# A change to a kernel

A Trainium2 kernel in Tile. Each change is traced through the code before it is run; then its result is given, and at the end why.

## The inputs

From the reference program:

~~~python
kernel_name = 'mk_gnn_preln_d1_gnn_r8_da88e5'
~~~

The reference program's inputs, by name, type and shape:

~~~text
x: float32 [12500, 128]
src: int32 [412500]
dst: int32 [412500]
edge_attr_64: float32 [412500, 64]
L0_gnn_Wn: float32 [128, 128]
L0_gnn_bn: float32 [128]
L0_gnn_Wq: float32 [128, 128]
L0_gnn_bq: float32 [128]
L0_gnn_Wk: float32 [128, 128]
L0_gnn_bk: float32 [128]
L0_gnn_Wv: float32 [128, 128]
L0_gnn_bv: float32 [128]
L0_gnn_We: float32 [64, 128]
L0_gnn_be: float32 [128]
L0_gnn_A1: float32 [384, 128]
L0_gnn_b1: float32 [128]
L0_gnn_A2: float32 [128, 8]
L0_gnn_b2: float32 [8]
L0_gnn_gamma: float32 [128]
L0_gnn_beta: float32 [128]
~~~

## The kernel

This version passes the check below. Parts that the changes do not touch are left out, as marked.

~~~python
from contextlib import ExitStack
from itertools import chain
import concourse.bass as bass
import concourse.tile as tile
from concourse import mybir
from concourse.bass import ds, ts
from concourse.masks import make_identity
from concourse._compat import with_exitstack
FP = mybir.dt.float32
BF = mybir.dt.bfloat16
F16 = mybir.dt.float16
I32 = mybir.dt.int32
U8 = mybir.dt.uint8
AF = mybir.ActivationFunctionType
ALU = mybir.AluOpType
AX = mybir.AxisListType
ET = mybir.EngineType
PSUM = bass.MemoryType.PSUM
DRAM = bass.MemoryType.DRAM
P = 128
D = 128
DE = 64
H = 8
EPS = 1e-5
SLOPE = 0.2
SUPER = 8
WIN = 42
QUAD = 4
UNIT = (2, 3, 4)
RING = 70
RROWS = 16
UNIT_TILES = 14
LANES = 8
QBLOCKS = 10
TABS = 3
OUT = 128
STR = 5
DIG = 10
PIECE = 100
ROW = 2 * D + 1
MARK = 2048.0
MAGIC = float(3 << 22)
NGRP = 4
AHEAD_GRP = 6
NB = 4
FIRST = 1
BEHIND = 3
AHEAD = 115
LEAD = 4
SURE = 3.75
CHUNKS = ((95, 7), (73, 7), (68, 6), (57, 5), (46, 4), (37, 3), (27, 3))
BECAUSE = "worked out within these bounds on the chip"
def _ceil(a, b):
    return -(-a // b)
def interleave(*jobs):
    jobs = [[g, max(n, 1), 0] for g, n in jobs]
    while jobs:
        job = min(jobs, key=lambda j: (j[2] + 0.5) / j[1])
        try:
            next(job[0])
            job[2] += 1
        except StopIteration:
            jobs.remove(job)
def some_steps(job, n):
    for _ in range(n):
        next(job, None)
        yield
class Later:
    def __init__(self):
        self.now = 0
        self.todo = {}
    def after(self, steps, job):
        self.todo.setdefault(self.now + steps, []).append(job)
    def step(self):
        self.now += 1
        for job in self.todo.pop(self.now, []):
            job()
    def rest(self):
        while self.todo:
            self.step()
            yield
@with_exitstack
def kernel_body(ctx: ExitStack, tc: tile.TileContext, n_edges, x, src, dst, ea, w_nv, w_qt, w_kt,
                    w_et, a1, a2, rows, cols, b2, out):
    nc = tc.nc
    NP = x.shape[0]
    NTN = NP // P
    NT = src.shape[1]
    NG = NT // SUPER
    NBIN = DIG * DIG
    assert NTN <= NBIN <= OUT and 2 * 5 * DIG <= NBIN and NG <= 512 and NP >= WIN
    chunks = []
    g0 = 0
    whole = sum(n for n, _ in CHUNKS)
    for i, (n, _) in enumerate(CHUNKS):
        n = NG - g0 if i == len(CHUNKS) - 1 else max(1, round(NG * n / whole))
        chunks.append((g0, n))
        g0 += n
    NC = len(chunks)
    means = [(min((g0 + n) * SUPER * P, n_edges) - g0 * SUPER * P) / NTN for g0, n in chunks]
    tiles_of = []
    for c in reversed(range(NC)):
        mean = sum(means[c:])
        needed = mean + SURE * mean ** 0.5 - P * sum(tiles_of)
        tiles_of.insert(0, max(_ceil(int(needed) + 1, P), CHUNKS[c][1]))
    chunks = [(g0, n, t, NTN * t) for (g0, n), t in zip(chunks, tiles_of)]
    unit_of = [max(u for u in UNIT if u == UNIT[0] or u * t <= UNIT_TILES) for t in tiles_of]
    units_in = [_ceil(NTN, u) for u in unit_of]
    sizes = [max(t for _, _, _, t in chunks[c::TABS]) * P for c in range(TABS)]
    assert all(chunks[c][3] * P == sizes[c] for c in range(TABS)) and all(u in UNIT for u in unit_of)
    base_of = [sum(sizes[:c % TABS]) for c in range(NC)]
    most_cols = max(n for _, n, _, _ in chunks) * SUPER
    spare = sum(sizes)
    assert all((n * SUPER) % (8 * STR) in (0, *range(LANES, 8 * STR)) for _, n, _, _ in chunks)
    from_slot = []
    carried = 0
    for c in range(TABS):
        mean = means[c] + carried
        carried = max(0, mean - tiles_of[c] * P)
        from_slot.append(min(tiles_of[c] * P, 8 * int((mean - SURE * mean ** 0.5) / 8)))
        assert 0 <= tiles_of[c] * P - from_slot[c] <= 2 * P
    room = [from_slot[c] if c < TABS else tiles_of[c] * P for c in range(NC)]
    most_tiles = max(u * t for u, t in zip(unit_of, tiles_of))
    NU = max(units_in)
    def quads_of(ct, nb):
        apart = [(s * ct + a, s * ct + min(a + QUAD, ct)) for s in range(nb) for a in range(0, ct, QUAD)]
        whole = [(a, min(a + QUAD, nb * ct)) for a in range(0, nb * ct, QUAD)]
        return apart if len(apart) == len(whole) else whole
    units = []
    start = 0
    for c, (_, _, ct, _) in enumerate(chunks):
# ... lines 132 to 137 left out
        for u in range(units_in[c]):
            nb = min(un, NTN - u * un)
            units.append({"c": c, "u": u, "b": u * un, "nb": nb, "ct": ct, "n": nb * ct, "quads": quads_of(ct, nb),
                          "nq": nq, "lag": lag, "start": start})
            start += nq
    first_unit = [sum(units_in[:c]) for c in range(NC)]
    const = ctx.enter_context(tc.tile_pool(name="const", bufs=1))
    keep = ctx.enter_context(tc.tile_pool(name="keep", bufs=1))
    dram = ctx.enter_context(tc.tile_pool(name="dram", bufs=1, space=DRAM))
    hn_tab = dram.tile([NP, D], FP, name="hn_tab")
    q_tab = dram.tile([NP, 3 * D], BF, name="q_tab")
    kv_tab = dram.tile([NP, 6 * D], BF, name="kv_tab")
    off_d = dram.tile([NT, P], U8, name="off_d")
    pl_d = dram.tile([4 * most_tiles, P], U8, name="pl_d")
    qrow_d = dram.tile([P, NT], I32, name="qrow_d")
    flag_d = dram.tile([P, NT], FP, name="flag_d")
    tab = dram.tile([spare + 8 * STR * P, ROW], FP, name="tab")
    late = ctx.enter_context(tc.tile_pool(name="late", bufs=1))
# ... lines 156 to 159 left out
    def wait_for(ins, other, reason):
        tc.add_manual_dep(ins, other.name, mybir.DependencyInfo(mybir.DependencyClass.Sync, mybir.DependencyReason.DATA),
                          reason=reason)
    def clear_ends(c):
        size = chunks[c][2] * P
        k = size - from_slot[c]
        for b in range(NTN if k > 0 else 0):
            at = base_of[c] + (b + 1) * size
            i = nc.sync.dma_start(out=tab[at - k:at, :].rearrange("(p j) r -> p (j r)", j=2), in_=blank[0:k // 2, :])
            for other in chain(*sent[:c]):
                tc.declare_no_dep(i.ins, other, reason="edges of the chunks before take no slot that is zeroed")
            ends_of[c].append(i.ins)
            yield
    ident = const.tile([P, P], FP, name="ident")
    make_identity(nc, ident)
    ident_b = const.tile([P, P], BF, name="ident_b")
    nc.vector.tensor_copy(ident_b, ident)
    minus_b = const.tile([P, P], BF, name="minus_b")
    nc.vector.tensor_scalar(minus_b, ident, -1.0, None, op0=ALU.mult)
    ones = const.tile([P, P], FP, name="ones")
    nc.vector.memset(ones, 1.0)
    scratch = ExitStack()
    once = scratch.enter_context(tc.tile_pool(name="once", bufs=1))
    first = once.tile([P, P], FP, name="first")
    nc.gpsimd.memset(first, 1.0)
    nc.gpsimd.affine_select(out=first, in_=first, compare_op=ALU.is_gt, fill=0.0, base=0,
                            pattern=[[1, P]], channel_multiplier=-1)
    nc.vector.scalar_tensor_tensor(first, ident, MARK, first, op0=ALU.mult, op1=ALU.add)
    first_b = const.tile([P, P], F16, name="first_b")
    nc.vector.tensor_copy(first_b, first)
    rest_b = const.tile([P, P], F16, name="rest_b")
    nc.vector.tensor_sub(rest_b, ones, first)
    def iota(name, n, base, step, mult, kind=FP, p=P, pattern=None):
        i = once.tile([p, n], I32, name=name + "_i")
        nc.gpsimd.iota(i, pattern=pattern or [[step, n]], base=base, channel_multiplier=mult)
        f = const.tile([p, n], kind, name=name)
        nc.vector.tensor_copy(f, i)
        return f
    slot_of = [iota(f"slot_of{c}", ct, 0, 1, ct) for c, (_, _, ct, _) in enumerate(chunks)]
    filled = [late.tile([P, NTN], FP, name=f"filled{c}") for c in range(3)]
    carry = [late.tile([P, NTN], FP, name=f"carry{c}") for c in range(2)]
    hole = late.tile([P, 8], FP, name="hole")
    hole_i = late.tile([P, 8], I32, name="hole_i")
    zeros = late.tile([P, ROW], FP, name="zeros")
    nc.vector.memset(zeros, 0.0)
    shift_of = [late.tile([P, 1], FP, name=f"shift_of{c}") for c in range(2)]
    iota_f = iota("iota_f", P, 1, 1, 0)
    bins_f = iota("bins_f", NBIN, 0, 1, 0)
    bins_b = const.tile([P, NBIN, STR], BF, name="bins_b")
    nc.vector.tensor_copy(bins_b, bins_f.unsqueeze(2).to_broadcast([P, NBIN, STR]))
    edge_f = iota("edge_f", 8 * STR, 0, P, 1)
    part1 = iota("part1", 1, 1, 0, 1)
    row_f = iota("row_f", 1, 0, 0, 1, p=STR * DIG)
    tens_f = iota("tens_f", DIG, 0, STR, 0, p=STR * DIG)
    rows_in = const.tile([STR * DIG, DIG], FP, name="rows_in")
    nc.vector.tensor_scalar(tens_f, tens_f, row_f, None, op0=ALU.subtract)
    nc.vector.tensor_scalar(rows_in, tens_f, 0.0, None, op0=ALU.is_le)
    nc.vector.scalar_tensor_tensor(rows_in, tens_f, -float(STR), rows_in, op0=ALU.is_gt, op1=ALU.mult)
    same = const.tile([STR * DIG, STR], FP, name="same")
    first_row = once.tile([STR * DIG, 1], FP, name="first_row")
# ... lines 220 to 222 left out
    third = const.tile([P, 1], FP, name="third")
# ... lines 224 to 228 left out
    a2_sb = const.tile([P, 32], FP, name="a2_sb")
    nc.vector.memset(a2_sb, 0.0)
    nc.scalar.dma_start(out=a2_sb[:, :H], in_=a2)
    b2_col = const.tile([P, 1], FP, name="b2_col")
# ... lines 233 to 236 left out
    w_ea = const.tile([P, 2, D], FP, name="w_ea")
    pools = [ctx.enter_context(tc.tile_pool(name="count", bufs=2)), ctx.enter_context(tc.tile_pool(name="plan", bufs=1)),
             ctx.enter_context(tc.tile_pool(name="ps_c", bufs=1, space=PSUM))]
    beside = []
    def pools_of(c):
        return beside if c == 1 else pools
    ps_t = ctx.enter_context(tc.tile_pool(name="ps_t", bufs=1, space=PSUM))
    t_bank = ps_t.tile([P, 512], FP, name="t_bank")
    with tc.tile_pool(name="bias_row", bufs=1) as bp:
        b2_row = bp.tile([1, 4, 32], FP, name="b2_row")
# ... lines 247 to 254 left out
    beta3 = const.tile([3, D], BF, name="beta3")
# ... lines 256 to 258 left out
    place1 = keep.tile([P, NT], U8, name="place1")
    block = keep.tile([P, NT], U8, name="block")
    base_i = keep.tile([1, NG], I32, name="base_i")
    trips = keep.tile([1, NC + 1], I32, name="trips")
    left = keep.tile([P, 1], FP, name="left")
    nc.vector.memset(left, 0.0)
    t_end = n_edges // P
    live = keep.tile([P, NT - t_end + 1], FP, name="live")
    slots = {}
    bounds = {}
    def index(c):
        g0, n, _, _ = chunks[c]
        t0, m = g0 * SUPER, n * SUPER
        raw_src, raw_dst = (xp.tile([P, most_cols], I32, name=name)[:, :m] for name in ("raw_src", "raw_dst"))
# ... lines 273 to 275 left out
        whole, f, offset = (xp.tile([P, most_cols + STR], FP, name=name)[:, :m] for name in ("whole", "f", "offset"))
# ... lines 277 to 284 left out
        head = xp.tile([1, NG], FP, name="head")
# ... lines 286 to 293 left out
        nc.vector.scalar_tensor_tensor(raw_src, f, float(P), whole, op0=ALU.mult, op1=ALU.add)
        inside = xp.tile([P, most_cols + STR], FP, name="whole")[:, :m]
# ... lines 296 to 298 left out
        nc.vector.scalar_tensor_tensor(inside, offset, float(WIN), inside, op0=ALU.is_lt, op1=ALU.mult)
# ... lines 300 to 309 left out
        for k, at in enumerate(range(0, m, QUAD * P)):
# ... lines 311 to 315 left out
            off_t = xp.tile([P, QUAD, P], U8, name=f"off_t{k % 2}")
# ... lines 317 to 325 left out
    def index_steps(c):
        return 12 + 2 * _ceil(chunks[c][1] * SUPER, QUAD * P)
    def whole_run():
        if t_end < NT:
            e_i = xp.tile([P, NT - t_end], I32, name="e_i")
            nc.gpsimd.iota(e_i, pattern=[[P, NT - t_end]], base=t_end * P, channel_multiplier=1)
            nc.vector.tensor_scalar(live[:, :NT - t_end], e_i, float(n_edges), None, op0=ALU.is_lt)
        bound_i = xp.tile([1, NG], I32, name="bound_i")
        nc.gpsimd.iota(bound_i, pattern=[[AHEAD, NG]], base=FIRST * NB * P - BEHIND * AHEAD - WIN, channel_multiplier=0)
        bounds["all"] = xp.tile([1, NG], FP, name="bound")
        nc.vector.tensor_scalar(bounds["all"], bound_i, float(NP - WIN), None, op0=ALU.min)
# ... lines 337 to 339 left out
    def count(c):
        g0, n, _, _ = chunks[c]
        cp, ip, ps_c = pools_of(c)
        hist = ps_c.tile([P, 512], FP, name="run")
# ... lines 344 to 348 left out
        for p0 in range(first_tile, last_tile, piece):
            w = min(piece, last_tile - p0)
            deep = ip.tile([P, piece], FP, name="f" if c == 0 else "deep")
            nc.vector.tensor_scalar(deep[:, :w], block[:, p0:p0 + w], 0.5, 1.0 / DIG, op0=ALU.add, op1=ALU.mult)
            nc.vector.tensor_scalar(deep[:, :w], deep[:, :w], -0.5, None, op0=ALU.add)
            nc.vector.tensor_scalar(deep[:, :w], deep[:, :w], MAGIC, None, op0=ALU.add)
            hi = cp.tile([P, piece], BF, name="hi")
# ... lines 356 to 358 left out
            lo = ip.tile([P, piece], BF, name="lo")
            if w % STR:
                nc.vector.memset(lo[:, w:], -1.0)
            nc.vector.scalar_tensor_tensor(lo[:, :w], hi[:, :w], -float(DIG), block[:, p0:p0 + w],
                                           op0=ALU.mult, op1=ALU.add)
            for t0 in range(0, w, wide):
                groups = _ceil(min(wide, w - t0), STR)
                if c == 0:
                    both = [xp.tile([P, wide * DIG], F16, name=f"one{i}_{t0 // wide % 2}") for i in range(2)]
                else:
                    one = cp.tile([P, NBIN, STR], F16, name="one").rearrange("p a b -> p (a b)")
                    both = [one[:, i * wide * DIG:(i + 1) * wide * DIG] for i in range(2)]
                two = []
                for v, o in zip((hi, lo), both):
                    o = o.rearrange("p (g b k) -> p g b k", b=DIG, k=STR)
                    nc.vector.tensor_tensor(
                        o[:, :groups], v[:, t0:t0 + groups * STR].rearrange("p (g k) -> p g k", k=STR).unsqueeze(2)
                        .to_broadcast([P, groups, DIG, STR]),
                        bins_b[:, :DIG, :].unsqueeze(1).to_broadcast([P, groups, DIG, STR]), op=ALU.is_equal)
                    two.append(o)
                yield
                for g in range(groups):
# ... lines 381 to 384 left out
        below[c] = so = pools_of(c)[1].tile([STR * DIG, STR + 1, DIG], FP, name="below")
        nc.vector.memset(so[:, 0, :], 0.0)
        nc.vector.tensor_mul(so[:, 1:, :], hist[:STR * DIG, :STR * DIG].rearrange("p (k b) -> p k b", k=STR),
                             same.unsqueeze(2).to_broadcast([STR * DIG, STR, DIG]))
        for k in range(2, STR + 1):
            nc.vector.tensor_add(so[:, k, :], so[:, k, :], so[:, k - 1, :])
        yield
    def over_rows(a):
        return rows_in[:, a:a + 1].to_broadcast([STR * DIG, P])
    def plan(c):
        ct = chunks[c][2]
        _, ip, ps_c = pools_of(c)
        bank = ps_c.tile([P, 512], FP, name="run")
# ... lines 398 to 401 left out
        least = ip.tile([P, 2], FP, name="least")
        here = filled[c % 3]
        if c == 0:
            nc.vector.tensor_reduce(least[:, 1:2], bank[:, 0:NTN], AX.X, ALU.max)
        else:
            nc.vector.tensor_add(here, bank[:, 0:NTN], carry[(c - 1) % 2])
            nc.vector.tensor_reduce(least[:, 1:2], here, AX.X, ALU.max)
        nc.vector.tensor_scalar(least[:, 1:2], least[:, 1:2], MARK, 1e6, op0=ALU.is_ge, op1=ALU.mult)
        nc.vector.tensor_scalar(here, bank[:, 0:NTN] if c == 0 else here, least[:, 1:2], None, op0=ALU.subtract)
        nc.vector.tensor_scalar(shift_of[c % 2], least[:, 1:2], base_of[c] - MARK, None, op0=ALU.add)
        if c < NC - 1:
            nc.vector.tensor_scalar(carry[c % 2], here, -float(ct * P), 0.0, op0=ALU.add, op1=ALU.max)
            nc.vector.tensor_scalar(carry[c % 2], carry[c % 2], float(room[c + 1]), None, op0=ALU.min)
        if c < TABS:
            nc.vector.tensor_reduce(least[:, 0:1], here, AX.X, ALU.min)
            nc.vector.tensor_scalar(trips[:, c:c + 1], least[0:1, 0:1], float(from_slot[c]), None, op0=ALU.is_lt)
        yield
    def clear_holes(c):
        ct = chunks[c][2]
        some = values(trips[0:1, c:c + 1], ET.Pool, 1)[0]
        for arm in tc.Switch({ET.Pool: some}, 2):
            for b in range(NTN if arm == 1 else 0):
                nc.gpsimd.tensor_scalar(hole[:, 0:ct], slot_of[c], filled[c % 3][:, b:b + 1], float(base_of[c] + b * ct * P - spare),
                                        op0=ALU.is_ge, op1=ALU.mult)
                nc.gpsimd.tensor_tensor(hole[:, 0:ct], hole[:, 0:ct], slot_of[c], op=ALU.add)
                nc.gpsimd.tensor_scalar(hole_i[:, 0:ct], hole[:, 0:ct], float(spare), None, op0=ALU.add)
                for j in range(ct):
                    i = nc.gpsimd.indirect_dma_start(
                        out=tab[:, :], out_offset=bass.IndirectOffsetOnAxis(ap=hole_i[:, j:j + 1], axis=0),
                        in_=zeros, in_offset=None)
                    for other in chain(sent[c - 1] if c else (), sent[c], sent[c + 1]):
                        tc.declare_no_dep(i.ins, other, reason="what is zeroed is no edge's slot")
                    holes_of[c].append(i.ins)
    def values(row, engine, high):
        return nc.values_load_multi_w_load_instructions(
            row, engines=[engine], min_val=0, max_val=high, skip_runtime_bounds_check_because=BECAUSE)[1]
    def place_slots(c):
        g0, n, ct, tiles = chunks[c]
# ... lines 440 to 442 left out
        slots[c] = [late.tile([P, batch], I32, name=f"slots{c % 2}_{k}") for k in range(_ceil(nt, batch))]
        flags = {}
        first_none = max(0, t_end - g0 * SUPER)
        run = ps_c.tile([P, 512], FP, name="run")
# ... lines 447 to 450 left out
        if c > 0:
            nc.vector.tensor_add(strips[:, :NTN, :], strips[:, :NTN, :],
                                 carry[(c - 1) % 2].unsqueeze(2).to_broadcast([P, NTN, STR]))
        ones_of = {}
        def select(t0):
            m = min(STR, nt - t0)
            one = cp.tile([P, NBIN, STR], F16, name="one")
            nc.vector.tensor_tensor(
                one[:, :, :m], bins_b[:, :, :m],
                block[:, g0 * SUPER + t0:g0 * SUPER + t0 + m].unsqueeze(1).to_broadcast([P, NBIN, m]), op=ALU.is_equal)
            ones_of[t0] = one[:, :, :m]
        def add(t0, matrix):
            o = ones_of[t0]
            nc.tensor.matmul(strips[:, :, :o.shape[2]], lhsT=matrix, rhs=o, start=False, stop=False, skip_group_check=True)
        to_put = []
        def put_flags():
            for t0, t1, rank in to_put:
                nc.sync.dma_start(out=flag_d[:, g0 * SUPER + t0:g0 * SUPER + t1], in_=rank[:, :t1 - t0])
            to_put.clear()
        def settle(t0, t1):
# ... lines 471 to 475 left out
            rank = cp.tile([P, 8 * STR], FP, name="rank")
            most = base_of[c] + ct * P
            nc.vector.tensor_scalar(rank[:, :m], num, float(most + (room[c + 1] if c < NC - 1 else 0)), None, op0=ALU.is_ge)
            nc.vector.scalar_tensor_tensor(rank[:, :m], blk, float(OUT), rank[:, :m], op0=ALU.is_ge, op1=ALU.max)
            to = cp.tile([P, 8 * STR], FP, name="to")
            if c < NC - 1:
                nxt = chunks[c + 1][2] * P
                far = cp.tile([P, 8 * STR], FP, name="far")
                nc.vector.tensor_scalar(far[:, :m], num, float(most), None, op0=ALU.is_ge)
                nc.vector.tensor_scalar(to[:, :m], blk, float(nxt - ct * P), float(base_of[c + 1] - most), op0=ALU.mult, op1=ALU.add)
                nc.vector.tensor_mul(far[:, :m], far[:, :m], to[:, :m])
# ... lines 487 to 496 left out
            some = cp.tile([P, 1], FP, name="some")
# ... lines 498 to 501 left out
        for t0 in range(0, nt, STR):
# ... lines 503 to 508 left out
            if t0 == done:
                flags[t0] = cp.tile([P, batch], FP, name="num")
# ... lines 511 to 518 left out
    def ready(c):
        yield from count(c)
        yield from plan(c)
        yield from place_slots(c)
    def ready_steps(c):
        nt = chunks[c][1] * SUPER
        return _ceil(nt, (8 if c == 0 else 5) * STR) + 4 + 2 * _ceil(nt, STR)
    def ready_planned():
        return _ceil(chunks[0][1] * SUPER, 8 * STR) + 3
    def ready_enough():
        return ready_steps(0) - 2 * _ceil(chunks[0][1] * SUPER, STR) + 2 * 8 + 1
    def nodes():
        xts, hns, partss, parts2s, tpos, hTs, means, sqs, rs, mp = {}, {}, {}, {}, {}, {}, {}, {}, {}, {}
        size = {b: min(NB, NTN - b * NB) for b in range(_ceil(NTN, NB))}
        def load(b):
            n = size[b]
            xts[b] = np_.tile([P, NB, D], FP, name="xt")
            nc.sync.dma_start(out=xts[b][:, :n, :], in_=x_c[:, b * NB:b * NB + n, :])
        def centre(b):
            n, y = size[b], xts[b][:, :size[b], :]
            mean = np_.tile([P, NB], FP, name="mean_n")
            nc.vector.tensor_reduce(mean[:, :n], y, AX.X, ALU.add)
            nc.vector.tensor_scalar(mean[:, :n], mean[:, :n], 1.0 / D, None, op0=ALU.mult)
            nc.vector.tensor_sub(y, y, mean[:, :n].unsqueeze(2).to_broadcast([P, n, D]))
        def square(b):
            n = size[b]
            sqs[b] = np_.tile([P, NB, D], FP, name="sq_n")
            nc.scalar.activation(sqs[b][:, :n, :], xts[b][:, :n, :], AF.Square)
        def spread(b):
            n = size[b]
            var = np_.tile([P, NB], FP, name="var_n")
            nc.vector.tensor_reduce(var[:, :n], sqs.pop(b)[:, :n, :], AX.X, ALU.add)
            rs[b] = np_.tile([P, NB], FP, name="rstd_n")
            nc.vector.tensor_scalar(rs[b][:, :n], var[:, :n], 1.0 / D, EPS, op0=ALU.mult, op1=ALU.add)
        def root(b):
            nc.scalar.activation(rs[b][:, :size[b]], rs[b][:, :size[b]], AF.Sqrt)
        def scale(b):
            n, y = size[b], xts[b][:, :size[b], :]
            r = rs.pop(b)
            nc.vector.reciprocal(r[:, :n], r[:, :n])
            nc.vector.tensor_mul(y, y, r[:, :n].unsqueeze(2).to_broadcast([P, n, D]))
        def turn(b):
            tpos[b] = tps.tile([P, NB, P], FP, name="tp")
            xt = xts.pop(b)
            for j in range(size[b]):
                nc.tensor.transpose(tpos[b][:, j, :], xt[:, j, :], ident)
        def relu(b):
            n = size[b]
            hTs[b] = np_.tile([P, NB, P], FP, name="hT")
            nc.scalar.activation(hTs[b][:, :n, :], tpos.pop(b)[:, :n, :], AF.Relu)
            hns[b] = np_.tile([P, NB, D], FP, name="hn")
            partss[b] = np_.tile([P, NB, 3, D], BF, name="parts")
            parts2s[b] = np_.tile([P, NB, 3, 2 * D], BF, name="parts2")
        def project(b, j):
            mp[b, j] = mps.tile([P, 4, D], FP, name="mp")
            nc.tensor.matmul(mp[b, j].rearrange("p a d -> p (a d)"), lhsT=hTs[b][:, j, :],
                             rhs=w_all.rearrange("p a d -> p (a d)"), start=True, stop=False, skip_group_check=True)
        def biases(b, j):
            m = mp[b, j]
            nc.vector.tensor_add(m[:, 1:4:2, :], m[:, 1:4:2, :], bias_all[:, 1:4:2, :])
            nc.vector.tensor_add(hns[b][:, j, :], m[:, 0, :], bias_all[:, 0, :])
        def part(b, j, s):
            nc.scalar.activation(parts2s[b][:, j, s, :], mp[b, j][:, 2:4, :], AF.Copy)
            if s < 2:
                nc.vector.tensor_copy(partss[b][:, j, s, :], mp[b, j][:, 1, :])
            else:
                nc.scalar.activation(partss[b][:, j, s, :], mp[b, j][:, 1, :], AF.Copy)
        def take(b, j, s):
            nc.tensor.matmul(mp[b, j][:, 2:4, :], lhsT=minus_b, rhs=parts2s[b][:, j, s, :], start=False, stop=False,
                             skip_group_check=True)
            nc.tensor.matmul(mp[b, j][:, 1, :], lhsT=minus_b, rhs=partss[b][:, j, s, :], start=False, stop=s == 1,
                             skip_group_check=True)
        def store(b):
            t0, n = b * NB, size[b]
            i = nc.scalar.dma_start(out=kv_c[:, t0:t0 + n, :], in_=parts2s.pop(b)[:, :n].rearrange("p t s d -> p t (s d)"))
            for other in win_loads:
                tc.declare_no_dep(i.ins, other, reason="windows before lie in nodes that were done by then")
            nc.scalar.dma_start(out=hn_c[:, t0:t0 + n, :], in_=hns.pop(b)[:, :n, :])
            nc.scalar.dma_start(out=q_c[:, t0:t0 + n, :], in_=partss.pop(b)[:, :n].rearrange("p t s d -> p t (s d)"))
            stored[0] += n
        when = {}
        def at(t, order, job, *args):
            when.setdefault(t, []).append((order, len(when.get(t, ())), job, args))
# ... lines 602 to 623 left out
    acc = ctx.enter_context(tc.tile_pool(name="acc", bufs=1)).tile([P, NTN, D], FP, name="acc")
    most = late.tile([P, 1], FP, name="most")
    sums = late.tile([P, 1], FP, name="sums")
    less_of = [late.tile([P, NU], FP, name=f"less_of{c}") for c in range(2)]
    nothing = late.tile([P, 1], FP, name="nothing")
    nc.vector.memset(nothing, 1e30)
    sums_of = [late.tile([P, NU], FP, name=f"sums_of{c}") for c in range(2)]
    def sum_chunk(c, most_in):
# ... lines 632 to 635 left out
        if c > 0:
            fade = late.tile([P, 1], FP, name="fade_sums")
# ... lines 638 to 641 left out
        part = late.tile([P, 1], FP, name="part_sums")
# ... lines 643 to 645 left out
    def newest(top_of, old, new, pool):
        top = pool.tile([P, 1], FP, name="top")
        nc.vector.tensor_reduce(top, top_of, AX.X, ALU.max)
        nc.tensor.transpose(t_bank[0:1, 0:P], top, ident)
        top1 = pool.tile([1, 1], FP, name="top1")
        nc.vector.tensor_reduce(top1, t_bank[0:1, 0:P], AX.X, ALU.max)
        nc.tensor.matmul(t_bank[:, 0:1], lhsT=ones[0:1, :], rhs=top1, start=True, stop=True)
        shift = pool.tile([P, 2], FP, name="shift")
# ... lines 654 to 656 left out
        fade = pool.tile([P, 1], FP, name="fade")
        nc.scalar.activation(fade, shift[:, 1:2], AF.Exp, bias=shift[:, 0:1], scale=1.0)
        return fade, shift[:, 0:1]
    rring = ctx.enter_context(tc.tile_pool(name="pr", bufs=1)).tile([P, RROWS, ROW], FP, name="row")
    main = ctx.enter_context(ExitStack())
    p2 = main.enter_context(tc.tile_pool(name="p2", bufs=3))
    p1 = main.enter_context(tc.tile_pool(name="p1", bufs=2))
    ps_row = main.enter_context(tc.tile_pool(name="ps_row", bufs=2, space=PSUM))
    xp = setup.enter_context(tc.tile_pool(name="index", bufs=1))
# ... lines 666 to 668 left out
    np_ = setup.enter_context(tc.tile_pool(name="nodes", bufs=2))
# ... lines 670 to 672 left out
    weights = setup.enter_context(tc.tile_pool(name="weights", bufs=1))
    blank = weights.tile([P, 2 * ROW], FP, name="blank")
    nc.vector.memset(blank, 0.0)
    w_all = weights.tile([P, 4, D], FP, name="w_all")
    bias_all = weights.tile([P, 4, D], FP, name="bias_all")
    with tc.tile_pool(name="prep", bufs=1) as prep, tc.tile_pool(name="prep_ps", bufs=1, space=PSUM) as pps:
        row_bc = prep.tile([P, 3, D], FP, name="row_bc")
# ... lines 680 to 683 left out
        a1_sb = prep.tile([P, 3, D], FP, name="a1_sb")
        nc.sync.dma_start(out=a1_sb, in_=a1.rearrange("(s p) d -> p s d", p=P))
        wt = prep.tile([P, 3, D], FP, name="wt")
        for i, w in enumerate((w_qt, w_kt, w_et)):
            nc.sync.dma_start(out=wt[:, i, :], in_=w)
        col = prep.tile([P, 3], FP, name="col")
        nc.sync.dma_start(out=col, in_=cols)
        fold = pps.tile([P, 4, D], FP, name="fold")
# ... lines 692 to 696 left out
        colb = prep.tile([P, 3, P], FP, name="colb")
        for i in range(3):
            nc.vector.tensor_copy(colb[:, i, :], col[:, i:i + 1].to_broadcast([P, P]))
        bias_ps = pps.tile([P, D], FP, name="bias_ps")
# ... lines 701 to 706 left out
        mean = prep.tile([P, 4], FP, name="mean_w")
# ... lines 708 to 712 left out
        beta = prep.tile([1, D], FP, name="beta")
        beta_parts = prep.tile([1, 3, D], BF, name="beta_parts")
# ... lines 715 to 720 left out
    tps = setup.enter_context(tc.tile_pool(name="t_ps", bufs=1, space=PSUM))
    mps = setup.enter_context(tc.tile_pool(name="m_ps", bufs=2, space=PSUM))
    beside += [setup.enter_context(tc.tile_pool(name="count1", bufs=2)), setup.enter_context(tc.tile_pool(name="plan1", bufs=1)),
               setup.enter_context(tc.tile_pool(name="ps_c1", bufs=1, space=PSUM))]
    def nodes_for(g):
        while stored[0] * P < min(NP, FIRST * NB * P + AHEAD * (g - BEHIND)):
            next(node_steps)
    def first_nodes():
        while stored[0] < FIRST * NB and next(node_steps, 0) is None:
            yield
# ... lines 731 to 761 left out
    def first_stage():
# ... lines 763 to 767 left out
        def load(g):
# ... lines 769 to 771 left out
            ea_g = p2.tile([P, halves * P], FP, name="ea_t")
# ... lines 773 to 775 left out
            kv = p2.tile([3 * WIN, 2 * D], BF, name="kv")
# ... lines 777 to 779 left out
            offs = p2.tile([3 * WIN, SUPER * P], U8, name="offs")
# ... lines 781 to 783 left out
        def select(g):
            ea_g, kv, offs = got[g]
            sel = p1.tile([3 * WIN, SUPER * P], BF, name="sel")
            for k in range(2):
                part = ts(k, halves * P)
                nc.vector.tensor_scalar(sel[:, part], offs[:, part], third[:3 * WIN, :], None, op0=ALU.is_equal)
            got[g] = ea_g, kv, sel
        def evict(g, k, bank):
            at = (g * halves + k) * 2 % RROWS
            row = rring[:, at:at + 2, :]
            if k % 2 == 0:
                nc.scalar.activation(rring[:, at:at + 4, 0:1].rearrange("p (k b) r -> p k (b r)", b=2),
                                     place1[:, g * SUPER:(g + 1) * SUPER].rearrange("p (b k) -> p k b", b=2)[:, k:k + 2, :],
                                     AF.Copy)
            nc.scalar.activation(row[:, :, 1:ROW], bank, AF.Copy)
            for b in range(2):
                scatter(chunk_of[g], g, b * halves + k, row[:, b, :])
# ... lines 801 to 803 left out
        for g in range(NG):
            for k in range(halves):
                later.step()
                ea_g, kv, sel = got[g]
                bank = ps_row.tile([P, 2, 2 * D], FP, name="row_ps")
# ... lines 809 to 823 left out
    def second_stage():
        rows_of, qws, plss, state = {}, {}, {}, {}
        held = pb.tile([P, RING, ROW], FP, name="rows_of")
        held_q = pb.tile([P, QBLOCKS, 3 * D], BF, name="qw")
        state["s_ps"] = ps_s.tile([P, 512], FP, name="s_ps")
# ... lines 829 to 843 left out
        def load_q(i):
            b, nb = units[i]["b"], units[i]["nb"]
            qws[i] = held_q[:, q_place[i]:q_place[i] + nb, :]
            nc.sync.dma_start(out=qws[i], in_=q_tab.rearrange("(p t) d -> p t d", p=P)[:, b:b + nb, :])
        def places(i):
            n = units[i]["n"]
            nc.tensor.transpose(t_bank[:n, 0:P], rows_of[i][:, 0:n, 0:1].rearrange("p j r -> p (j r)"), ident)
        def put_places(i):
            n = units[i]["n"]
            plT = p3.tile([most_tiles, P], U8, name=f"plT{i % 2}")
            nc.scalar.activation(plT[:n, :], t_bank[:n, 0:P], AF.Copy)
            at = i % 4 * most_tiles
            queue = nc.sync if units[i]["c"] == NC - 1 else nc.scalar
            queue.dma_start(out=pl_d[at:at + n, :], in_=plT[:n, :])
        def spread_places(i):
            n = units[i]["n"]
            plss[i] = p1.tile([P, most_tiles * P], U8, name="pls")
            at = i % 4 * most_tiles
            nc.sync.dma_start(out=plss[i][:, 0:n * P], in_=pl_d[at:at + n, :].rearrange("t e -> (t e)").unsqueeze(0)
                              .to_broadcast([P, n * P]))
        def select(i):
            n = units[i]["n"] * P
            size = QUAD * P if units[i]["c"] < NC - 1 else n
            sel = p1.tile([P, most_tiles * P], BF, name="sel_q")
            for a in range(0, n, size):
                b = min(a + size, n)
                nc.vector.tensor_scalar(sel[:, a:b], plss[i][:, a:b], part1, None, op0=ALU.is_equal)
            plss[i] = sel
        def turn(i, q):
            a, b = units[i]["quads"][q]
            ct = units[i]["ct"]
            h_ps = ps_h.tile([P, QUAD * P], FP, name="h_ps")
# ... lines 876 to 879 left out
            for s in range(a // ct, (b - 1) // ct + 1):
                x0, x1 = max(a, s * ct), min(b, (s + 1) * ct)
                for k in range(3):
                    nc.tensor.matmul(h_ps[:, (x0 - a) * P:(x1 - a) * P], lhsT=qws[i][:, s, ts(k, D)],
                                     rhs=plss[i][:, x0 * P:x1 * P], start=False, stop=k == 2, skip_group_check=True)
        def steep(i, q):
            a, b = units[i]["quads"][q]
            m = b - a
            h_ps = state.pop((i, q))[:, 0:m * P]
            low = p3.tile([P, QUAD * P], FP, name="low")[:, 0:m * P]
            nc.scalar.activation(low, h_ps, AF.Copy, scale=SLOPE)
            nc.vector.tensor_max(rows_of[i][:, a:b, 1:D + 1],
                                 h_ps.rearrange("p (j e) -> p j e", j=m), low.rearrange("p (j e) -> p j e", j=m))
        def heads_of(i):
            n = units[i]["n"]
            for r in range(4):
                nc.tensor.matmul(state["s_ps"][32 * r:32 * (r + 1), 0:n * 32].rearrange("p (t e) -> p t e", t=n), lhsT=a2_sb,
                                 rhs=rows_of[i][:, 0:n, 1 + 32 * r:1 + 32 * (r + 1)], start=True, stop=True,
                                 skip_group_check=True)
        def add_bias(i):
            n = 32 * units[i]["n"]
            state["z"] = p3.tile([P, most_tiles * 32], FP, name="z")
            nc.scalar.activation(state["z"][:, 0:n], state["s_ps"][:, 0:n], AF.Identity, bias=b2_col)
        def by_slot(i):
            n = 32 * units[i]["n"]
            state["zt"] = p3.tile([P, most_tiles * 32], FP, name="zt")
            nc.vector.transpose(state["zt"][:, 0:n], state["z"][:, 0:n])
        def scores(i):
            w = units[i]
            c, b, nb, ct, n = w["c"], w["b"], w["nb"], w["ct"], w["n"]
            none = ps.tile([P, most_tiles], FP, name="none")[:, 0:n]
            nc.vector.tensor_tensor(none.rearrange("p (u j) -> p u j", u=nb), slot_of[c].unsqueeze(1).to_broadcast([P, nb, ct]),
                                    filled[c % 3][:, b:b + nb].unsqueeze(2).to_broadcast([P, nb, ct]), op=ALU.is_ge)
            summed = ps.tile([P, most_tiles], FP, name="summed")[:, 0:n]
# ... lines 914 to 916 left out
            state["score", i] = score = ps.tile([P, most_tiles], FP, name="score")
            state["top"] = ps.tile([P, 1], FP, name="top_of")
            nc.vector.tensor_tensor_reduce(score[:, 0:n], summed, none, 1.0, -3e38, op0=ALU.add, op1=ALU.max,
                                           accum_out=state["top"])
        def spread_top(i):
            nc.tensor.matmul(state["s_ps"][:, 0:P], lhsT=state["top"].to_broadcast([P, P]), rhs=ident, is_transpose=True,
                             start=True, stop=True, skip_group_check=True)
        def before(i):
            return less_of[units[i - 1]["c"] % 2][:, units[i - 1]["u"]:units[i - 1]["u"] + 1] if i > 0 else nothing
        def greatest(i):
            c, u = units[i]["c"], units[i]["u"]
            nc.vector.tensor_scalar(state["s_ps"][:, 0:P], state["s_ps"][:, 0:P], -1.0, before(i), op0=ALU.mult, op1=ALU.min,
                                    accum_out=less_of[c % 2][:, u:u + 1])
        def pieces(i):
            w = units[i]
            old = unit_of[w["c"] - 1]
            return w["b"] // old, (w["b"] + w["nb"] - 1) // old - w["b"] // old + 1
        def exponentials(i):
            c, u, n = units[i]["c"], units[i]["u"], units[i]["n"]
            score = state["score", i][:, 0:n]
            less = less_of[c % 2][:, u:u + 1]
            nc.scalar.activation(score, score, AF.Exp, bias=less, accum_out=sums_of[c % 2][:, u:u + 1])
            if c > 0:
                u0, k = pieces(i)
                state["fade", i] = ps.tile([P, UNIT[-1]], FP, name="fade_of")
                nc.scalar.activation(state["fade", i][:, 0:k], less_of[1 - c % 2][:, u0:u0 + k], AF.Exp, bias=less, scale=-1.0)
        def add_weights(c):
            sum_chunk(c, p3.tile([P, NU], FP, name="most_in"))
        def weights(i, q):
            state["w", i, q] = ws = []
            a, b = units[i]["quads"][q]
            for t in range(a, b):
                w = pw.tile([P, P], FP, name="w")
                ws.append(w)
                if units[i]["c"] == NC - 1 and t == b - 1:
                    state["peak", i, q] = w, t
                    continue
                nc.vector.tensor_scalar(w, iota_f, rows_of[i][:, t, 0:1], state["score", i][:, t:t + 1],
                                        op0=ALU.is_equal, op1=ALU.mult)
        def peaks(i, q):
            w, t = state.pop(("peak", i, q))
            nc.scalar.activation(w, iota_f, AF.Abs, bias=rows_of[i][:, t, 0:1], scale=-1.0)
            nc.scalar.activation(w, w, AF.Relu, bias=state["score", i][:, t:t + 1], scale=-4.0)
        def products(i, q):
            ct = units[i]["ct"]
            if q == 0:
                state["o_ps"] = ps_o.tile([P, 512], FP, name="o_ps")
            for t, w in enumerate(state.pop(("w", i, q)), units[i]["quads"][q][0]):
                nc.tensor.matmul(state["o_ps"][:, ts(t // ct, D)], lhsT=w, rhs=rows_of[i][:, t, D + 1:ROW], start=t == 0,
                                 stop=t % ct == ct - 1, skip_group_check=True)
        def add_sums(i):
            w = units[i]
            c, b, nb = w["c"], w["b"], w["nb"]
            state.pop(("score", i))
            if c == 0:
# ... lines 972 to 982 left out
        def at(when, turn_, job, *args):
            plan_of.setdefault(when, []).append((turn_, len(plan_of[when]) if when in plan_of else 0, job, args))
# ... lines 985 to 1019 left out
    def ring(size, length, done):
        place, owner, free = [], [None] * size, []
        for i, w in enumerate(units):
            at = place[-1] + length(units[i - 1]) if i else 0
            if at + length(w) > size:
                at = 0
            place.append(at)
            free.append(max((done(units[j]) for j in owner[at:at + length(w)] if j is not None), default=None))
            owner[at:at + length(w)] = [i] * length(w)
        return place, free
# ... lines 1030 to 1037 left out
    def load_at(i):
        return load_times[i]
    def all_sums():
        nu, un = units_in[NC - 1], unit_of[NC - 1]
        most_in = late.tile([P, NU], FP, name="most_in")
        most_of = late.tile([P, nu, un], FP, name="most_of")
        nc.vector.tensor_scalar(most, less_of[(NC - 1) % 2][:, nu - 1:nu], -1.0, None, op0=ALU.mult)
        sum_chunk(NC - 1, most_in)
        nc.vector.tensor_copy(most_of, most_in[:, 0:nu].unsqueeze(2).to_broadcast([P, nu, un]))
        return most_of.rearrange("p u b -> p (u b)")[:, 0:NTN]
    def count_left():
        nc.tensor.matmul(t_bank[:, 0:1], lhsT=ones, rhs=left, start=True, stop=True)
        nc.vector.tensor_scalar(trips[:, NC:NC + 1], t_bank[0:1, 0:1], 0.0, None, op0=ALU.is_gt)
    flag_of = []
    def any_left():
        flag_of.append(nc.values_load(trips[0:1, NC:NC + 1], min_val=0, max_val=1, skip_runtime_bounds_check_because=BECAUSE))
        yield
    def other_edges(most_of):
        with tc.tile_pool(name="others", bufs=1) as op, tc.tile_pool(name="others_ps", bufs=1, space=PSUM) as ops_:
            for arm in tc.Switch(flag_of[0], 2):
                if arm == 0:
                    continue
                with tc.For_i(0, NG, 1) as g:
                    b2_bc = op.tile([P, H], FP, name="b2_bc")
                    nc.sync.dma_start(out=b2_bc, in_=b2.to_broadcast([P, H]))
                    nc.vector.tensor_scalar(b2_bc, b2_bc, bend / H, None, op0=ALU.mult)
                    ea_t = op.tile([P, halves * P], FP, name="ea_t")
                    nc.sync.dma_start(out=ea_t, in_=ea.rearrange("g p f -> p g f")[:, ds(g, 1), :].rearrange("p a f -> p (a f)"))
                    to = op.tile([P, SUPER], I32, name="to_n")
                    nc.sync.dma_start(out=to, in_=dst[:, ds(g * SUPER, SUPER)])
                    qrow = op.tile([P, SUPER], I32, name="qrow_n")
                    nc.sync.dma_start(out=qrow, in_=qrow_d[:, ds(g * SUPER, SUPER)])
                    flag = op.tile([P, SUPER], FP, name="flag")
                    nc.sync.dma_start(out=flag, in_=flag_d[:, ds(g * SUPER, SUPER)])
                    qf = op.tile([P, SUPER], FP, name="qf")
                    nc.vector.tensor_copy(qf, qrow)
                    blk = op.tile([P, SUPER], FP, name="blk")
# ... lines 1075 to 1078 left out
                    pl = op.tile([P, SUPER], FP, name="pl")
                    nc.vector.scalar_tensor_tensor(pl, blk, -float(P), qf, op0=ALU.mult, op1=ALU.add)
                    row_f = op.tile([P, SUPER], FP, name="row_f")
# ... lines 1082 to 1084 left out
                    z = op.tile([P, SUPER, H], FP, name="z_n")
                    v = op.tile([P, SUPER, D], FP, name="v_n")
                    for k in range(SUPER):
                        kv = op.tile([P, 6 * D], BF, name="kv_n")
                        nc.gpsimd.indirect_dma_start(out=kv, out_offset=None, in_=kv_tab[:, :],
                                                     in_offset=bass.IndirectOffsetOnAxis(ap=to[:, k:k + 1], axis=0))
                        qr = op.tile([P, 3 * D], BF, name="qr")
                        nc.gpsimd.indirect_dma_start(out=qr, out_offset=None, in_=q_tab[:, :],
                                                     in_offset=bass.IndirectOffsetOnAxis(ap=qrow[:, k:k + 1], axis=0))
                        whole = op.tile([P, 2 * D], FP, name="whole_n")
# ... lines 1095 to 1101 left out
                        bank = ops_.tile([P, 512], FP, name="bank")
# ... lines 1103 to 1105 left out
                        low = op.tile([P, D], FP, name="low_n")
                        nc.vector.tensor_scalar(low, hid, SLOPE, None, op0=ALU.mult)
                        nc.vector.tensor_max(hid, hid, low)
                        bank = ops_.tile([P, 512], FP, name="bank")
                        nc.tensor.transpose(bank[:, 0:P], hid, ident)
                        hT = op.tile([P, P], FP, name="hT_n")
                        nc.vector.tensor_copy(hT, bank[:, 0:P])
                        bank = ops_.tile([P, 512], FP, name="bank")
# ... lines 1114 to 1116 left out
                    sc = op.tile([P, SUPER], FP, name="sc")
                    nc.vector.tensor_reduce(sc, z, AX.X, ALU.add)
                    nc.vector.tensor_scalar(sc, sc, 1.0 / bend, None, op0=ALU.mult)
                    none = op.tile([P, SUPER], FP, name="none_n")
# ... lines 1121 to 1124 left out
                    part = op.tile([P, 1], FP, name="part_n")
# ... lines 1126 to 1131 left out
                    with tc.For_i(0, NTN, 1) as b:
                        here = op.tile([P, SUPER], FP, name="here")
                        nc.vector.tensor_tensor(here, blk, bins_f[:, ds(b, 1)].to_broadcast([P, SUPER]), op=ALU.is_equal)
                        bank = ops_.tile([P, 512], FP, name="bank")
                        for k in range(SUPER):
                            w = op.tile([P, P], FP, name="w_n")
# ... lines 1138 to 1146 left out
    def fetch(k, pair):
        t0, n = groups[k]
        tiles.append(pair)
        xt, hn = pair
        nc.sync.dma_start(out=hn, in_=hn_v[:, t0:t0 + n, :])
        nc.sync.dma_start(out=xt, in_=x_v[:, t0:t0 + n, :])
    def fetch_early():
        for k in range(early):
            at = 2 * NGRP * D * k
            fetch(k, [spare_rows[:, at + i * NGRP * D:at + (i + 1) * NGRP * D].rearrange("p (t d) -> p t d", t=NGRP)
                      for i in range(2)])
            yield
# ... lines 1159 to 1162 left out
    for c in range(NC + 1):
# ... lines 1164 to 1186 left out
        if c == 0:
# ... lines 1188 to 1192 left out
            pb = main.enter_context(tc.tile_pool(name="pb", bufs=1))
            ps = main.enter_context(tc.tile_pool(name="ps", bufs=5))
            pq = main.enter_context(tc.tile_pool(name="pq", bufs=4))
            pw = main.enter_context(tc.tile_pool(name="pw", bufs=8))
            p3 = main.enter_context(tc.tile_pool(name="p3", bufs=1))
            ps_h = main.enter_context(tc.tile_pool(name="ps_h", bufs=2, space=PSUM))
            ps_s = main.enter_context(tc.tile_pool(name="ps_s", bufs=1, space=PSUM))
            ps_o = main.enter_context(tc.tile_pool(name="ps_o", bufs=1, space=PSUM))
# ... lines 1201 to 1207 left out
    with tc.tile_pool(name="last", bufs=1, reuse_waits="tile") as lp:
        gamma = lp.tile([P, D], FP, name="gamma")
        ones3 = lp.tile([3, P], BF, name="ones3")
        nc.vector.memset(ones3, 1.0)
        def fetch_late(k):
            fetch(k, [lp.tile([P, NGRP, D], FP, name=f"{v}{k}")[:, :groups[k][1], :] for v in ("xt", "hn")])
# ... lines 1214 to 1222 left out
        rinv = lp.tile([P, 1], FP, name="rinv")
        nc.vector.reciprocal(rinv, t_bank[:, 0:1])
        nc.vector.tensor_scalar(part_of, part_of, rinv, None, op0=ALU.mult)
        var = lp.tile([P, NTN], FP, name="var")
        with tc.tile_pool(name="out_ps", bufs=5, space=PSUM) as ops_:
            for k, ((t0, n), (xt, hn)) in enumerate(zip(groups, tiles)):
# ... lines 1229 to 1232 left out
                bank = ops_.tile([P, NGRP, D], FP, name="out_ps")[:, :n, :]
# ... lines 1234 to 1251 left out
def kernel(x, src, dst, edge_attr_64, **weights):
# ... lines 1253 to 1260 left out
    def columns(v):
        return np.ascontiguousarray(np.pad(v, (0, edges - e)).reshape(edges // P, P).T)
# ... lines 1263 to 1279 left out
    ins = [nc.dram_tensor(f"in_{k}", a.shape, mybir.dt.from_np(a.dtype), kind="ExternalInput").ap()
           for k, a in arrays.items()]
    out = nc.dram_tensor("out", (nodes, D), FP, kind="ExternalOutput").ap()
# ... lines 1283 to 1287 left out
~~~

## The check

Each version is built for the chip and then run in the instruction-level simulator with its race detector on. The run must end, and the outputs must be finite and agree with the reference within bounds. A version can fail by a data race, a semaphore race, a deadlock, NaN or inf, wrong values, a read of memory that it has not written, or a refusal by the build. The simulator fills memory that was never written with NaN and refuses most reads of bytes that still belong to an earlier tile. Tile gives a tile its slot at its first write; tiles of one tag take their slots in the order in which the code first writes them, while other ready work may be reordered; a deadlock over slots is found when the kernel is built. The race detector takes semaphore waits and drains, with what follows from them, as order. Queue order serves between TensorE's matmuls and transposes, except in the row-tile case below; on another engine it does not order a compute instruction's write after an earlier compute instruction's read, whatever the distance. It also counts as data races, when nothing orders them, two engines on one PSUM bank and 32-partition quadrant, reads included; two matmuls from different row tiles of one tiling mode into one bank and quadrant; and two Pool instructions in which different Q7 cores both read or both write the same 16 partitions, the cores being counted from each operand's start partition. A wait on an engine's compute instruction covers its earlier compute instructions. Most reads of SBUF or PSUM bytes last written under another tensor's name are refused, padding included.

## Change 1, to the kernel above

~~~diff
--- before.py
+++ after.py
@@ -27,9 +27,9 @@
 WIN = 42
 QUAD = 4
 UNIT = (2, 3, 4)
-RING = 70
+RING = 72
 RROWS = 16
-UNIT_TILES = 14
+UNIT_TILES = 12
 LANES = 8
 QBLOCKS = 10
 TABS = 3
@@ -45,10 +45,10 @@
 NB = 4
 FIRST = 1
 BEHIND = 3
-AHEAD = 115
+AHEAD = 190
 LEAD = 4
 SURE = 3.75
-CHUNKS = ((95, 7), (73, 7), (68, 6), (57, 5), (46, 4), (37, 3), (27, 3))
+CHUNKS = ((57, 4), (43, 4), (43, 4), (43, 3), (33, 3), (33, 3), (33, 3), (33, 3), (33, 3), (33, 3), (19, 2))
 BECAUSE = "worked out within these bounds on the chip"
 def _ceil(a, b):
     return -(-a // b)
@@ -196,7 +196,7 @@
         nc.vector.tensor_copy(f, i)
         return f
     slot_of = [iota(f"slot_of{c}", ct, 0, 1, ct) for c, (_, _, ct, _) in enumerate(chunks)]
-    filled = [late.tile([P, NTN], FP, name=f"filled{c}") for c in range(3)]
+    filled = [late.tile([P, NTN], FP, name=f"filled{c}") for c in range(4)]
     carry = [late.tile([P, NTN], FP, name=f"carry{c}") for c in range(2)]
     hole = late.tile([P, 8], FP, name="hole")
     hole_i = late.tile([P, 8], I32, name="hole_i")
@@ -400,7 +400,7 @@
                              stop=a == DIG - 1, skip_group_check=True)
         yield
         least = ip.tile([P, 2], FP, name="least")
-        here = filled[c % 3]
+        here = filled[c % 4]
         if c == 0:
             nc.vector.tensor_reduce(least[:, 1:2], bank[:, 0:NTN], AX.X, ALU.max)
         else:
@@ -421,7 +421,7 @@
         some = values(trips[0:1, c:c + 1], ET.Pool, 1)[0]
         for arm in tc.Switch({ET.Pool: some}, 2):
             for b in range(NTN if arm == 1 else 0):
-                nc.gpsimd.tensor_scalar(hole[:, 0:ct], slot_of[c], filled[c % 3][:, b:b + 1], float(base_of[c] + b * ct * P - spare),
+                nc.gpsimd.tensor_scalar(hole[:, 0:ct], slot_of[c], filled[c % 4][:, b:b + 1], float(base_of[c] + b * ct * P - spare),
                                         op0=ALU.is_ge, op1=ALU.mult)
                 nc.gpsimd.tensor_tensor(hole[:, 0:ct], hole[:, 0:ct], slot_of[c], op=ALU.add)
                 nc.gpsimd.tensor_scalar(hole_i[:, 0:ct], hole[:, 0:ct], float(spare), None, op0=ALU.add)
@@ -909,7 +909,7 @@
             c, b, nb, ct, n = w["c"], w["b"], w["nb"], w["ct"], w["n"]
             none = ps.tile([P, most_tiles], FP, name="none")[:, 0:n]
             nc.vector.tensor_tensor(none.rearrange("p (u j) -> p u j", u=nb), slot_of[c].unsqueeze(1).to_broadcast([P, nb, ct]),
-                                    filled[c % 3][:, b:b + nb].unsqueeze(2).to_broadcast([P, nb, ct]), op=ALU.is_ge)
+                                    filled[c % 4][:, b:b + nb].unsqueeze(2).to_broadcast([P, nb, ct]), op=ALU.is_ge)
             summed = ps.tile([P, most_tiles], FP, name="summed")[:, 0:n]
             zt = state["zt"][:, 0:32 * n].rearrange("p (t h) -> p t h", h=32)
             nc.vector.tensor_reduce(summed, zt[:, :, 0:H], AX.X, ALU.add, apply_absolute_value=True)
~~~

### Trace

1. The diff, in order.
- `RING` 70 to 72: `held` becomes [P, 72, 257] FP. `UNIT_TILES` 14 to 12 caps the choice in `unit_of`, on which `most_tiles`, `NU` and the tiles sized by them depend.
- `AHEAD` 115 to 190: alters the window bounds in `whole_run` and the node target in `nodes_for`.
- `CHUNKS`: 11 entries instead of 7. It alters `NC`, tiles per block, table bases, `trips`, `slot_of` and parities.
- `filled`: four buffers, with `c % 4` in `plan`, `clear_holes` and `scores`.

2. Sizes. Both `CHUNKS` lists sum to 403 groups, which suggests NG = 403. The old list needs 35 tiles per block, which fits about 412,500 edges over NTN = 98. These numbers are inferred, since `kernel` is partly left out. Per block, 57 groups give a mean of 595.6, 43 give 449.3, 33 give 344.8 and the last 19 give about 196.8.

3. Does `tiles_of` stay as listed? From the end: 196.8 + 52.6 = 249.4 gives 2. With chunk 9 the sum is 541.6 + 87.3 − 256 = 372.9, giving 3. Chunk 4 needs 268, giving 3. Chunk 3 needs 350, giving 3. Chunk 2 needs 431, giving 4. Chunk 1 needs 383, and the listed 4 wins. Chunk 0 needs 484, giving 4. The result is 4,4,4,3,3,3,3,3,3,3,2, again 35 tiles.

4. Asserts on chunks. The residues of 8n modulo 40 are 16 for 57, 24 for 43, 24 for 33 and 32 for 19, all within 8..39. `sizes` takes the maximum over chunks c, c+3, c+6 and so on. It is 4 tiles for every region, equal to chunks 0, 1 and 2. `from_slot` is 504, then 440 (mean 532.9 with carry), then 384 (mean 470.2). The gaps are 8, 72 and 128, all at most 256. `blank[0:k // 2]` uses at most 64 partitions.

5. Units. `unit_of` is 3 where ct = 4 (12 tiles), and 4 where ct = 3 (12) or ct = 2 (8). `units_in` is 33 or 25, `NU` is 33 and `most_tiles` is 12. `s_ps` takes 12 × 32 = 384 of 512 columns. `o_ps` takes at most 4 × 128 = 512 columns, one 2 KiB bank.

6. Quads. For ct = 4, nb = 3, both lists have length 3 and `apart` is used. For ct = 3, nb = 4, `whole` has 3 against 4. The new ct = 2, nb = 4 gives whole quads (0,4) and (4,8). In `turn`, quad (4,8) runs s = 2 and 3 with columns 0..255 and 256..511. The last unit has b = 96, nb = 2, n = 4 and quad (0,4). In the last chunk, `weights` stores a peak tile for t = 3 and t = 7, and `peaks` pops one per quad. These cover all tiles.

7. `pieces` at the change of unit size. For c = 3, old = 3: b = 0 gives pieces 0..1, b = 4 gives 1..2, b = 8 gives 2..3 and b = 96 gives 32..32. At most 2 columns are used in a [P, 4] tile. Index 32 is the last column of `NU` = 33. `before(i)` at a chunk's first unit reads column 32 or 24 of the other parity, written by the preceding unit.

8. Carry. Chunk 0 overflows by about 84 per block into room 440. Chunk 3 holds 449 + carry against 384 and passes about 65 on. Chunk 4 passes about 26, and later chunks absorb it. Does a rare overrun lose edges? `left`, `trips[NC]` and `other_edges` exist for those, so statistics cost time rather than values.

9. `filled`. `plan(c)` writes `here = filled[c % 4]`; `scores` and `clear_holes` read `filled[c % 4]`. All three users changed, so no stale `% 3` remains in the printed code. The collision distance grows from three to four chunks, which only loosens the requirement. `late.tile` with distinct names gives each its own slot.

10. Two-deep state. `plan(c + 1)` overwrites the `carry` slot that `place_slots(c)` reads as `carry[(c - 1) % 2]`. `ready` yields from count, plan and place_slots in sequence for one chunk, so these keep program order if successive `ready` jobs do. The lines that start them are left out. `less_of` and `sums_of` are used in unit order; `sum_chunk(c)` placement is left out.

11. Table reuse. Scatters of chunk c can put overflow into region (c + 1) % 3, which chunk c − 2 used. The loads of chunk c − 2 must be issued before. The schedule (`lag`, the loop over c) is left out. The new steady chunks have 33 groups with 25 × 3 = 75 quads; the earlier code's last two chunks had 37 and 27 groups with 75 quads each. The `filled` change suggests longer overlap, so this remains a risk of wrong values that the printed lines do not establish.

12. Rings. `ring` wraps any unit that would not fit: 72 holds six units of 12 rows. `QBLOCKS` = 10 holds three units of nb = 3 or two of nb = 4. `free` takes the maximum release over previous owners, so placement follows the new lengths. The load-time lines are left out.

13. SBUF. `held` grows 2 × 1028 = 2056 B. `pls` saves 2 × 256, `sel_q` saves 2 × 512 and `z` with `zt` saves 2 × 256, together 2048 B. `less_of` and `sums_of` save 4 × 64 B against 392 B for the extra `filled`. `most_cols` falls from 760 to 456, relieving the setup pools by much more. On these items the net growth is small.

14. `AHEAD`. The bound is 512 − 3·190 − 42 + 190g: g = 0 gives −100, g = 1 gives 90, g = 2 gives 280, and the cap is NP − 42. Formerly g = 0 gave 125. The printed operation applies only `ALU.min`. Is a base of −100 then loaded for the first window? Where `head` meets the bound, and whether a later line raises it to zero, is left out of `index` and `load`. A base left negative would address before `kv_tab`; a base raised to zero lies in the first 512 stored nodes. The printed lines leave this open.

15. Is the no-dependency claim in `store` kept? `nodes_for(g)` stores at least 512 + 190(g − 3) nodes, while a window ends at or below that same number. For g below 3 the first 512 nodes suffice through `first_nodes`. The two uses move together, so the claim in `declare_no_dep` holds. A larger `AHEAD` also stores nodes earlier: 10,772 by g = 57, against 11,092 by g = 95 before, so all nodes remain near completion when the second stage begins.

16. `clear_holes` uses `sent[c + 1]` only for early chunks, and `hole[:, 0:ct]` needs 4 of 8 columns. Its Pool operands remain in SBUF; the Trainium skill's PSUM page bars GpSimd only from PSUM. Across Pool's Q7 cores each partition's work in its `tensor_scalar` and `tensor_tensor` instructions stays in its own lane.

17. Weighing. No printed line reaches a certain fault; asserts, shapes and space close with numbers. The riskiest new access is the first window's kv load with bound −100, followed by reuse of a table region by shorter chunks. For `filled`, the consistent `% 4` lines show that writer and readers use the same buffer; the window base lacks a printed closing line. The forecast is a pass, with moderate doubt toward an out-of-bounds access.

Verdict before the run: it passes the check (chance of passing: 60 in 100).

### Result

The version read memory that it had not written, or went out of bounds.

~~~text
OOBError: RegAP byte_offset=4294813696 out of bounds for memref kv_tab_65 with byte size max_offset=19267584
~~~

## Trying a fix

Step 14 found it. A `kv_tab` row is 1,536 bytes. The offset 4294813696 is 2^32 − 153,600, which is row −100, its bound for g = 0; 19267584 is the table's 12,544 rows. `bounds["all"]` needs a floor of zero; `AHEAD = 190` can stay.

~~~diff
--- before.py
+++ after.py
@@ -334,5 +334,5 @@
         nc.gpsimd.iota(bound_i, pattern=[[AHEAD, NG]], base=FIRST * NB * P - BEHIND * AHEAD - WIN, channel_multiplier=0)
         bounds["all"] = xp.tile([1, NG], FP, name="bound")
-        nc.vector.tensor_scalar(bounds["all"], bound_i, float(NP - WIN), None, op0=ALU.min)
+        nc.vector.tensor_scalar(bounds["all"], bound_i, float(NP - WIN), 0.0, op0=ALU.min, op1=ALU.max)
     x_c, hn_c, kv_c, q_c = (v.rearrange("(t p) d -> p t d", p=P) for v in (x, hn_tab, kv_tab, q_tab))
     win_loads = []
~~~

The bounds become 0, 90, 280 and so on, so the first window reads rows 0 to 41, inside the 512 nodes stored first. Later bounds and the claim in `store` are unchanged, and no tile or instruction is added. The remaining risk is a fault hidden until now in the eleven-chunk schedule, such as table regions reused too soon, whose lines are left out. A pass is likelier than not. Chance of passing: 80 in 100.

The patched version passed the check.

The run confirms that a floor on the bound is enough: `AHEAD = 190`, the eleven chunks, the rings and the fourth `filled` all stand, and no other fault showed, though the patched version was not run on a chip. The patch cures the fault, since the limit for group 0 becomes row 0, and adds no order. That the window then reads exactly rows 0 to 41 rests on left-out lines of `index` and `load`.

## Why change 1 failed

A window base must lie within the table at both ends. The printed clamp on the base's limit, `op0=ALU.min` against `NP - WIN`, guards only the top, so `FIRST * NB * P - BEHIND * AHEAD - WIN` must itself be at least zero or be raised to it. Before the change the limit for group 0 was 125, which protected the same lines without a floor.

On a chip (not run) the DMA would likely read foreign bytes, which as NaN patterns could spoil the selecting matmul, or hit an invalid address, which the Trainium skill's page on debugging hangs names as a cause of aborted DMAs.

The trace in hindsight. Step 14 reached the place and the exact value, "g = 0 gives −100", and saw that only `ALU.min` is applied. It then left the matter open, and step 17 forecast a pass on the ground that "No printed line reaches a certain fault". That assumed, without a line to support it, that something raises the base to zero. The printed code leaned the other way: the bound is a ceiling, its sole printed clamp is at `NP - WIN`, the printed `assert` names the window only in `NP >= WIN`, and the smallest earlier value was 125, so the kernel needed no lower clamp. A negative ceiling on a table row should have outweighed the hope of an unseen guard.

Step 15 checked that the window's end never passes the stored nodes, but not that its start is at least zero. Step 11 miscounts slightly: `25 × 3 = 75` takes every unit as full, but the last unit of a three-tile chunk has nb = 2 and n = 6, so its `quads` list has two entries and the chunk has 74, before and after the change alike; nothing turned on it. The table-reuse risk of step 11 was not what failed; the patched version keeps the same `CHUNKS` and passes the check.

To carry over. When a constant that is subtracted in an address bound grows, evaluate the bound at the first trip and require a lower clamp if it falls below zero; a `min` against the table's end does not supply one.
